# A change to a kernel

A Trainium2 kernel in Tile. Each change is traced through the code before it is run; then its result is given, and at the end why.

## The inputs

The reference program's inputs, by name, type and shape:

~~~text
x: float32 [16, 256, 320]
ctx_2048: float32 [16, 256, 512]
fside_S_0: float32 [256]
L0_xattn_Wq: float32 [320, 320]
L0_xattn_Wk: float32 [512, 320]
L0_xattn_Wv: float32 [512, 320]
L0_xattn_Wk_ip: float32 [512, 320]
L0_xattn_Wv_ip: float32 [512, 320]
L0_xattn_Wout: float32 [320, 320]
L0_xattn_bout: float32 [320]
L1_xattn_W_q: float32 [320, 320]
L1_xattn_W_k: float32 [512, 320]
L1_xattn_W_v: float32 [512, 320]
L1_xattn_W_k_ip: float32 [512, 320]
L1_xattn_W_v_ip: float32 [512, 320]
L1_xattn_W_out: float32 [320, 320]
L1_xattn_b_out: float32 [320]
~~~

## The kernel

This version passes the check below. Parts that the changes do not touch are left out, as marked.

~~~python
from contextlib import ExitStack
import concourse.bass as bass
import concourse.tile as tile
from concourse import mybir
from concourse.masks import make_identity
from concourse._compat import with_exitstack
F32 = mybir.dt.float32
FR = mybir.dt.float32r
AF = mybir.ActivationFunctionType
ALU = mybir.AluOpType
AX = mybir.AxisListType
PSUM = bass.MemoryType.PSUM
DRAM = bass.MemoryType.DRAM
B = 16
S = 256
H = 20
HP = 24
D = 16
CP = 384
E = 512
T0 = 77
NIP = 4
BI = B * NIP
T1 = S - NIP
DUP = S // 2 - NIP
SCALE = 0.25
EPS2 = 1e-24
NG = H // 4
# ... lines 29 to 34 stand in the diff
def RAMP(t):
    return t if t < -5 or t > 3 else (t + 5) * 0.375
PINNED = {getattr(mybir.EngineType, e) for e in ("PE",)}
BANKS = {"T": 2, "P": 1, "X": 3}
@with_exitstack
def xattn2(
    ctx: ExitStack,
    tc: tile.TileContext,
    xT_d: bass.AP,
    cT_d: bass.AP,
    cip_d: bass.AP,
    cipT_d: bass.AP,
    mk_d: bass.AP,
    wq0_d: bass.AP,
    wk0_d: bass.AP,
    wki0_d: bass.AP,
# ... lines 51 to 56 left out
    wki1_d: bass.AP,
# ... lines 58 to 65 left out
    out_d: bass.AP,
):
    nc = tc.nc
    f = lambda ap: ap.bitcast(F32)
    mm = nc.tensor.matmul
    def dma(out, in_):
        nc.sync.dma_start(*(f(ap) if ap.dtype == FR else ap for ap in (out, in_)))
    const = ctx.enter_context(tc.tile_pool(name="const", bufs=1))
    dram = ctx.enter_context(tc.tile_pool(name="dram", bufs=1, space=DRAM))
    ps = ctx.enter_context(tc.tile_pool(name="ps", bufs=2, space=PSUM))
    sb = ctx.enter_context(tc.tile_pool(name="sb", bufs=2))
    def bank(tag="X"):
# ... lines 78 to 84 stand in the diff
        size = 1
        for d in shape[1:]:
            size *= d
        if tag not in slots:
            slots[tag] = [0, dtype] + [const_tile([128, max(size, words.get(tag, 0))], f"{tag}_{i}", dtype) for i in range(bufs)]
        n, kind, *ring = slots[tag]
        assert kind == dtype and len(ring) == bufs, tag
        slots[tag][0] += 1
        t = ring[n % bufs][: shape[0], :size]
        names = "abcd"[: len(shape) - 1]
        if len(names) > 1:
            t = t.rearrange(f"p ({' '.join(names)}) -> p {' '.join(names)}", **dict(zip(names, shape[1:])))
# ... lines 97 to 103 stand in the diff
    make_identity(nc, ident)
    ident_r = const_tile([128, 128], "ident_r", FR)
    nc.scalar.copy(ident_r, ident)
    tmask = const_tile([128, 7], "tmask")
    dma(tmask, tmask_d)
    anchors = {}
    def queued(inst, *behind):
        for other in behind or [anchors.get(inst.ins.engine)]:
            if other is not None:
                tc.add_manual_dep(
                    inst.ins, other.ins.name, mybir.DependencyInfo(mybir.DependencyClass.NoSync, mybir.DependencyReason.DATA), reason="order"
                )
        return inst
    def anchor(inst):
        anchors[inst.ins.engine] = inst
# ... lines 119 to 126 stand in the diff
            if len(tags) > 1:
                new = () if i else range(len(parts))
            else:
                new = range(i + 1 if i else 0, min(i + 2, len(parts)))
            if i:
                halves(*ahead.pop(0), eng, wait)
            for j in new:
                src, hi, lo = parts[j]
                raw = buf(tags[j // 2 % len(tags)], [128, 512], bufs=2)
                shape = src.shape
                raw = raw[:, : shape[1]] if len(shape) == 2 else raw.rearrange("p (k n) -> p k n", k=shape[1])
                dma(raw, src)
                ahead.append((hi, lo, raw))
# ... lines 140 to 157 stand in the diff
            while sum(w[3] == tag for w in waiting) == rings[tag]:
                halves(*waiting.pop(0)[:3])
            raw = buf(tag, [128, 512], bufs=rings[tag])
            raw = raw[:, : src.shape[1]] if len(src.shape) == 2 else raw.rearrange("p (k n) -> p k n", k=src.shape[1])
            dma(raw, src)
            waiting.append((hi, lo, raw, tag))
        for w in waiting:
            halves(*w[:3])
    def prod(out, lhs, rhs, kt):
        terms = [(k, a, b) for k in range(kt) for a, b in ((0, 0), (0, 1), (1, 0))]
        first = last = None
        for i, (k, a, b) in enumerate(terms):
# ... lines 170 to 175 stand in the diff
            src = cT_d[:, b * S : (b + n) * S].rearrange("(k p) t -> p k t", p=128)[:, k : k + 3 - n]
            ct = buf("cta" if n == 1 or k < 2 else "ctb", [128, 2, 512], FR, bufs=SIZES["CTA" if n == 1 or k < 2 else "CTB"], name="ct")
            split = lambda t: t.rearrange("p (k t) -> p k t", t=n * S)
            parts.append((src, split(ct[:, 0]), split(ct[:, 1])))
            tiles.append(ct)
        yield from in_turn(parts, wait, "rawc raw" if b == 2 and n == 2 else "rawc", nc.gpsimd if wait and b != 2 else nc.vector)
        if n == 2:
            return lambda s, k: tiles[k][:, s].rearrange("p (b t) -> p b t", b=2)
        return lambda s, k: tiles[k // 2][:, s, (k % 2) * S : (k % 2 + 1) * S]
# ... lines 185 to 211 stand in the diff
        + [(rows(wvi0_d, k), wvit[k // 2][:, 0, k % 2], wvit[k // 2][:, 1, k % 2], ("rawc", "raw")[k % 2]) for k in range(4)],
# ... lines 213 to 219 stand in the diff
    dma(ind0, ind0_d)
    ind0r = buf("mt", [8, S], FR, name="ind0r")[:2]
    nc.scalar.copy(ind0r, ind0)
    for i in range(SIZES["NR"]):
        nc.gpsimd.memset(f(ks[i]), 0.0)
        nc.gpsimd.memset(f(qs[i]), 0.0)
        dma(ks[i][XROW + T0 : KS0], ind0r.unsqueeze(1).to_broadcast([2, 4, S]))
    V0W, V1W = 17, 22
    vr = [buf("vr", [128, 3, H * V0W + 16], bufs=3) for i in range(3)]
    vcols = lambda v, w: v[:, :, : H * w].rearrange("p t (h e) -> p t h e", e=w)
    for v in vr:
        nc.gpsimd.memset(v, 0.0)
        for t in range(2):
            nc.vector.tensor_scalar_add(
                vcols(v, V0W)[:, t, :, 16], vcols(v, V0W)[:, t, :, 16], tmask[:, t : t + 1]
            )
        nc.vector.memset(vcols(v, V0W)[:, 2, :, 16], 1.0)
    mk = const_tile([128, 8], "mk")
    bo = const_tile([128, 2, 3], "bo")
    zone = const_tile([128, 32], "zone")
# ... lines 240 to 252 stand in the diff
            tiles = context(2 * c, 2, 0.25)
            yield next(tiles)
            get("v0", 2 * c - 1)
# ... lines 256 to 290 stand in the diff
        yield
    def values0_(b):
        ct, i = ct0[b // 2], b % 2
        V = vr[(b + 2) % 3]
        for t, (w,), lo, sc in ((0, wv0, 0, tmask[:, 0:1]), (1, wvi0, 0, tmask[:, 1:2]), (2, wvi0, 128, 1.0)):
            vp = bank()[:, :320]
            prod(vp, lambda s, k: ct(s, k)[:, i, lo : lo + 128], lambda s, k: w(s, k), 4)
            nc.scalar.activation(
                vcols(V, V0W)[:, t, :, 0:16], vp.rearrange("p (h d) -> p h d", d=D), AF.Copy, scale=sc
            )
            yield
        return V
    def tokens0(b):
        ct, i = ct0[b // 2], b % 2
        M = buf("M", [T0, 2, S], FR, bufs=SIZES["M"])
        nc.gpsimd.memset(f(M[:, :, :T0]), 0.0)
        gp = bank()
        lo = 64
        prod(gp[:T0, : S - lo], lambda s, k: ct(s, k)[:, i, :T0], lambda s, k: ct(s, k)[:, i, lo:S], 4)
        src = gp[:T0, T0 - lo : S - lo]
        nc.scalar.activation(M[:, 0, T0:], src, AF.Copy, scale=0.5)
        nc.vector.scalar_tensor_tensor(M[:, 1, T0:], src, 0.5, f(M[:, 0, T0:]), op0=ALU.mult, op1=ALU.subtract)
        yield
        return M
    w1, v1t, gmt = {}, [], []
    def weights1():
        cipn = buf("rawc", [128, 512], bufs=2, name="cipn")[:BI]
        dma(cipn, cip_d)
        hop = w1["hop"] = dram.tile([128, CP], F32, name="hop")
        dma(hop, bmask_d)
        yield
        sq = buf("rawc", [128, 512], bufs=2, name="sq")[:BI]
        nc.vector.tensor_mul(sq, cipn, cipn)
        nrm = rn[:BI, 0:1]
        nc.vector.tensor_reduce(nrm, sq, axis=AX.X, op=ALU.add)
        yield
        nc.vector.tensor_scalar_max(nrm, nrm, EPS2)
        nc.gpsimd.memset(rn[:BI, 1:2], -0.5)
        nc.gpsimd.tensor_tensor(nrm, nrm, rn[:BI, 1:2], op=ALU.pow)
        yield
        dg = buf("rawc", [128, 512], bufs=2, name="dg")[:BI]
        nc.vector.memset(dg[:, BI : BI + 128], 1.0)
        nc.vector.tensor_scalar_mul(dg[:, :BI], ident[:BI, :BI], nrm)
        yield
        rp = bank()
        mm(rp[:, :BI], dg[:, BI : BI + 128], dg[:, :BI], start=True, stop=True)
        nc.vector.tensor_copy(rn, rp[:, :BI])
        cip = w1["cip"] = buf("kst", [128, 2, 4, BI], FR, bufs=SIZES["KST"], name="cip")
        raw = buf("rawc", [128, 4, BI], bufs=2, name="cipT")
        dma(raw, cipT_d.rearrange("(k p) n -> p k n", p=128))
        yield
        halves(cip[:, 0], cip[:, 1], raw, nc.vector, True)
# ... lines 343 to 353 stand in the diff
        cip = w1["cip"]
        wv = w1["wv"] = buf("wC", [128, 2, 4, H * D + NIP], FR)
        parts = [(wv1_d[k * 128 : (k + 1) * 128], wv[:, 0, k, : H * D], wv[:, 1, k, : H * D]) for k in range(4)]
        yield from in_turn(parts, 0.3, "rawc")
        wvi1 = yield from weights_by_column(wvi1_d, 0.3, "rawc")
        vip = buf("rawc", [128, 512], bufs=2, name="vip")[:BI, :CP]
        for m in range(3):
            ms = slice(m * 128, m * 128 + 128)
            vp = bank()[:BI, :128]
            prod(vp, lambda s, k: cip[:, s, k], lambda s, k: wvi1(s, k, ms), 4)
            nc.vector.tensor_copy(vip[:, ms], vp)
            yield
        ind1 = buf("M", [2, 2, S], FR, bufs=SIZES["M"], name="ind")
        nc.scalar.activation(ind1, ident[:2, :2].unsqueeze(2).to_broadcast([2, 2, S]), AF.Copy, scale=-1.0)
        w1["ind"] = ind1
        w1["bmask"] = f(buf("kb", [128, CP], FR, name="bmask"))
        dma(w1["bmask"], w1["hop"])
        dma(vipd, vip)
        for i in range(2):
# ... lines 373 to 375 left out
            nc.vector.tensor_scalar_add(vcols(v, V1W)[:, 1, :, 16], vcols(v, V1W)[:, 1, :, 16], tmask[:, 2:3])
            v1t.append(v)
        yield
    def weights2():
        wq.append((yield from weights(wq1_d, "wE", tmask[:, 3:4], 0.3, "rawc")))
    def weights4(l):
        wo.append((yield from weights((wo0_d, wo1_d)[l], "wF", tmask[:, 4:5], (0.1, 0.3)[l], "rawc")))
    def weights3():
        gm = buf("vr", [128, 3 * (H * V0W + 16)], FR, bufs=3, name="gm")
        gm = gm[:, : 7 * 128].rearrange("p (g n) -> p g n", n=128)
        nc.gpsimd.memset(f(gm), 0.0)
        gmt.append(gm)
        yield
        if len(gmt) == 2:
            one, two = [buf("rs", [128, 2 * S], bufs=2, name="one") for i in range(2)]
            w1["vb"], w1["mhalf"] = one[:, :CP], one[:, CP : CP + NG * 8]
            w1["pT"], w1["pip"] = two[:, :S], two[:, S:].rearrange("p (f c) -> p f c", c=32)
            nc.vector.memset(w1["mhalf"], -0.5)
            nc.gpsimd.memset(w1["pip"], 0.0)
    ct1, doubled = {}, {}
# ... lines 396 to 408 stand in the diff
        wv = w1["wv"]
        two = [buf("tph", [128, 2, S], FR, bufs=2, name="two") for i in range(2)]
        twice = doubled[b] = lambda k: two[k // 2][:, k % 2, :T1]
        for k in range(4):
            nc.gpsimd.tensor_copy(wv[:, :, k, H * D :], f(ct(slice(None), k)[:, :, T1:]))
        for k in range(4):
            nc.scalar.activation(twice(k), f(ct(1, k)[:, :T1]), AF.Copy, scale=2.0)
        yield
    def tokens1(b):
        ct = ct1[b]
        V, G, wv = v1t[b % 2], gmt[b % 2], w1["wv"]
        vc = vcols(V, V1W)
        tm = tmask[:, 2:3]
        twice = doubled[b]
        rnb = rn[:, 4 * b : 4 * b + 4].unsqueeze(1).to_broadcast([128, H, NIP])
        for t, lo, sc in ((0, 0, 1.0), (1, DUP, tm)):
            vp = bank()[:, : H * D + NIP]
            prod(vp, lambda s, k: ct(s, k)[:, lo : lo + 128], lambda s, k: wv[:, s, k], 4)
            nc.scalar.activation(
                vc[:, t, :, 0:16], vp[:, : H * D].rearrange("p (h d) -> p h d", d=D), AF.Copy, scale=sc
            )
            ip = vp[:, H * D :].unsqueeze(1).to_broadcast([128, H, NIP])
# ... lines 431 to 435 left out
        for t, lo in ((0, 0), (1, DUP)):
# ... lines 437 to 440 left out
            if t == 0:
                across = buf("sp", [128, 128], bufs=2, name="across")
                nc.gpsimd.memset(across[:, :4], 0.0)
                nc.scalar.copy(G[:, 0, :], g[:, 0:128])
                nc.scalar.copy(G[:, 1, 4:], g[:, 128:T1])
                nc.vector.tensor_sub(G[:, 4, :], g[:, 0:128], f(G[:, 0, :]))
                nc.vector.tensor_sub(across[:, 4:], g[:, 128:T1], f(G[:, 1, 4:]))
            else:
                nc.scalar.activation(G[:, 2, :], g[:, 0:128], AF.Copy, scale=tm)
                nc.scalar.activation(G[:, 3, 4:], g[:, 128:T1], AF.Copy, scale=tm)
# ... lines 451 to 453 left out
                nc.vector.scalar_tensor_tensor(
                    G[:, 6, 4:], g[:, 128:T1], tm, f(G[:, 3, 4:]), op0=ALU.mult, op1=ALU.subtract
# ... lines 456 to 458 left out
                nc.vector.tensor_add(G[:, 5, :], g[:, S : S + 128], f(G[:, 5, :]))
            yield
        return V, G
    def split(src, neg, eng, tag):
        hl = buf(tag, [128, 5, S], FR)
        order = queued if tag == "hq" else lambda inst: inst
        order(nc.scalar.copy(hl[:, 0:3], src))
        order(eng.tensor_sub(hl[:, 3:5], src[:, 0:2], f(hl[:, 0:2])))
        order(nc.vector.scalar_tensor_tensor(hl[:, 2], f(hl[:, 2]), neg, src[:, 2], op0=ALU.mult, op1=ALU.add))
        return hl
    def project(l, w, a, evac):
# ... lines 470 to 491 stand in the diff
        return x
    def queries0(b):
        x = x0 if b == 0 else load(xT_d[b], "xq")
        yield
        xs = split(x, tmask[:, 5:6], nc.gpsimd if b else nc.vector, "hq")
        yield
# ... lines 498 to 504 stand in the diff
        tps = []
        for t in range(2):
            sf = bank()
            for k in range(3):
                qt = lambda h: qh[:, h, k, t * 128 : (t + 1) * 128]
                for h in range(2):
                    mm(sf[:, : 2 * NT].rearrange("p (s n) -> p s n", s=2), qt(h), kt[:, k], start=k + h == 0, stop=k + h == 3)
            sp = buf("sp", [128, T0], bufs=2)
            nc.scalar.copy(sp, sf[:, NT : NT + T0])
            nc.vector.tensor_add(sp, sp, sf[:, :T0])
            mz = buf("mx", [128, 2], bufs=2)
            mx, zs = mz[:, 0:1], mz[:, 1:2]
            nc.vector.tensor_reduce(mx, sp, axis=AX.X, op=ALU.max)
            nc.vector.tensor_scalar_mul(mx, mx, -SCALE)
            tps.append((sp, mx, sp, zs))
            yield
        for sp, mx, tp, zs in tps:
            nc.scalar.activation(tp, sp, AF.Exp, bias=mx, scale=SCALE, accum_out=zs)
        yield
        for sp, mx, tp, zs in tps:
# ... lines 525 to 527 left out
        tpp = bank()
        for t in range(2):
            nc.tensor.transpose(tpp[:T0, t * 128 : (t + 1) * 128], tps[t][2], ident)
        tph = buf("tph", [T0, 2, S], FR, bufs=2)
        nc.scalar.copy(tph[:, 0], tpp[:T0, :S])
        nc.vector.tensor_sub(tph[:, 1], tpp[:T0, :S], f(tph[:, 0]))
        yield
        rs = buf("rs", [128, 2, S], bufs=2)
        rp = bank().rearrange("p (t q) -> p t q", t=2)
        for t in range(2):
            mm(rp[:, t], mh[:, 0, t * 128 : (t + 1) * 128], tph[:, 1], start=True, stop=False)
            mm(rp[:, t], mh[:, 1, t * 128 : (t + 1) * 128], tph[:, 0], start=False, stop=True)
        nc.scalar.activation(rs, rp, AF.Exp, scale=SCALE)
        yield
        return qd, tph, rs, mh
    QK, P, W, R = {}, {}, {}, {}
# ... lines 544 to 555 stand in the diff
                    dma(Q[XROW : XROW + T0], tph[:, 0:1].to_broadcast([T0, 4, S]))
                else:
                    dma(K[XROW : XROW + T0, :, T0:], mh[:, 0:1, T0:].to_broadcast([T0, 4, S - T0]))
    def stacks1(k):
        b, g = divmod(k - NS, NG)
        n = 2 * SIZES["NR"]
        i = ((NS - SIZES["NR"]) % SIZES["NR"]) * 2 + (k - NS) % n
        Q, K = QK[k] = [x[i // 2 % SIZES["NR"]][:, 2 * (i % 2) : 2 * (i % 2) + 2] for x in (qs, ks)]
        get("k1", b)
# ... lines 565 to 575 stand in the diff
        if t == 0:
            maxes[k] = buf("mn", [128, 2, 4, 2], FR, bufs=2)
        mn = maxes[k]
        sp = scores()
        for h in range(4):
            mm(sp[:, h], Q[: XROW + T0, h, t * 128 : (t + 1) * 128], K[: XROW + T0, h], start=True, stop=True)
        nc.vector.tensor_reduce(mn[:, t, :, 0], sp[:, :, :T0], axis=AX.X, op=ALU.max)
        anchor(nc.vector.tensor_reduce(mn[:, t, :, 1], sp[:, :, T0:], axis=AX.X, op=ALU.max))
    def maxima0(k, queue=nc.scalar):
        Q, mn = QK[k][0], maxes[k]
        mp = bank()
        for t in range(2):
            mm(mp[:8, t * 128 : (t + 1) * 128], mn[:, t].rearrange("p h a -> p (h a)"), ident_r, start=True, stop=True)
        mt = buf("mt", [8, S], FR)
        nc.scalar.copy(mt, mp[:8, :S])
        for h in range(4):
            issues[k] = queue.dma_start(f(Q[XROW + T0 : KS0, h]), f(mt[2 * h : 2 * h + 2]))
    def turned0(k, t):
        rs = get("s0", k // NG)[2]
        Q, K = QK[k]
        for p in range(2):
            if t == 0:
                P[k, p] = buf("P", [128, 2, 2, S], bufs=SIZES["NP"])
        st = [bank("T").rearrange("p (h t) -> p h t", h=2) for p in range(2)]
# ... lines 600 to 608 left out
    def attend0(k):
        b, g = divmod(k, NG)
        v, pv = get("v0", b), bank("P")
# ... lines 612 to 638 left out
    def settle0(b, g, pv):
        hn = hsn
        nt = buf("nt", [128, 2, 8, 32], bufs=2)
        nc.vector.transpose(nt.rearrange("p a f c -> p (a f c)"), pv)
        rz = pv[:, :16].rearrange("p (a f) -> p a f", a=2)
        nc.vector.reciprocal(rz, nt[:, :, :, 16])
        nc.vector.tensor_mul(rz[:, 1], rz[:, 1], mk)
        tmp = buf("tmp", [128, 2, 8, 16], bufs=2)
        nc.vector.tensor_mul(tmp, nt[:, :, :, 0:16], rz.unsqueeze(3).to_broadcast([128, 2, 8, 16]))
        nc.gpsimd.tensor_add(hn[:, g // 2, :, g % 2], tmp[:, 0], tmp[:, 1])
        if g == NG - 1:
            nc.gpsimd.tensor_copy(hn[:, 2, :, 1], hn[:, 2, :, 0])
            later(0.45, lambda: gather(0, b))
    def gather(l, b):
        n = l * B + b - 1
        while n >= 0 and ("taken", n) not in results:
            step((f"c{n // B}", n % B))
        hT = buf("hT", [128, 3, S])
        for p in range(3):
            nc.vector.transpose(hT[:, p], hsn[:, p].rearrange("p f r d -> p (f r d)"))
        results["gathered", l, b] = hT
        return hT
    def finish(l, b, hT, resid, extra=None):
        if extra is not None:
            yield from extra(hT)
        if l:
            yield
        hh = split(hT, tmask[:, 6:7], nc.vector, "ho")
        results["taken", l * B + b] = True
# ... lines 668 to 676 stand in the diff
    def image_scores(k, t, sp):
        b, g = divmod(k - NS, NG)
        if (g, t) == (0, 0):
            image[b] = buf("sq", [128, 2, 4, NG * NIP], bufs=2)
        sq = image[b]
        nc.vector.tensor_copy(sq[:, t, :, NIP * g : NIP * (g + 1)], sp[:, :, T1:S])
        if (g, t) == (NG - 1, 1):
            sd = dram.tile([128, 2, 4, NG * NIP], F32, tag="sd", name="sd", bufs=2)
            dma(sd, sq)
            later(0.6, lambda: image_out(b, sd))
    def image_out(b, sd):
# ... lines 688 to 694 stand in the diff
        if a:
            if t == 0:
                maxes[k + 2] = buf("mn", [128, 4, 4], FR, bufs=2)[:, :2]
            sp = scores()
        def turned():
            for j in range(2):
                for u in range(2):
                    rows = slice(64 * u, 64 * u + KS1)
                    mm(st[u][:, j], c[1][rows, j, lo : lo + 128], c[0][rows, j], start=True, stop=True)
        def plain():
            for j in range(2):
                for u in range(2):
                    rows = slice(64 * u, 64 * u + XROW)
                    mm(sp[:, 2 * u + j], a[0][rows, j, t * 128 : (t + 1) * 128], a[1][rows, j], start=True, stop=True)
            image_scores(k + 2, t, sp)
            anchor(nc.vector.tensor_reduce(maxes[k + 2][:, t], sp[:, :, :T1], axis=AX.X, op=ALU.max))
        if c:
            st = [bank("T").rearrange("p (h t) -> p h t", h=2) for u in range(2)]
            lo = (0, DUP)[t]
# ... lines 714 to 721 left out
    def maxima1(k):
        Q, mn = QK[k][0], maxes[k]
# ... lines 724 to 726 left out
        mt = buf("mt", [8, S], FR)[:4].unsqueeze(1)
        nc.scalar.copy(mt[:, 0], mp[:4, :S])
        for u in range(2):
            nc.scalar.dma_start(
                f(Q[64 * u + XROW : 64 * u + KS1]), f(mt[2 * u : 2 * u + 2].to_broadcast([2, 2, S]))
            )
    def rounded1(k, u):
        R[k, u] = buf("ctb", [128, 2, 2, S], FR, bufs=SIZES["CTB"], name="ph")
        W[k, u] = buf("wB", [128, 2, 2, S], bufs=SIZES["WB"], name="wt")
        for t in range(2):
            nc.scalar.activation(R[k, u][:, t], P[k, u][:, t], AF.Copy, scale=0.5)
            anchor(nc.gpsimd.tensor_sub(W[k, u][:, t], P[k, u][:, t], f(R[k, u][:, t])))
    blocks = (((0, 0), (2, 1), (4, 0), (5, 1)), ((1, 0), (3, 1), (6, 1)))
    def norm1(k, u, n):
        gm = get("t1", k // NG - B)[1]
        yp = bank().rearrange("p (h t) -> p h t", h=2)
        for i, (gb, kt) in enumerate(blocks[n]):
            mm(yp, gm[:, gb], R[k, u][:, kt], start=i == 0, stop=i == len(blocks[n]) - 1)
        nc.vector.tensor_mul(W[k, u][:, n], yp, W[k, u][:, n])
    def attend1(k):
        pv = bank("P")
        ours, before = k < 2 * NS, k > NS
        if ours:
            b, g = divmod(k - NS, NG)
            v = get("t1", b)[0]
            for n in range(2):
                for s in range(4):
                    h = V1W * (4 * g + s)
# ... lines 755 to 768 stand in the diff
        mine = k < 2 * NS
        yield lambda: both1(k, 0)
        yield lambda: (attend0 if k == NS else attend1)(k - 1)
        yield lambda: both1(k, 1)
        yield lambda: maxima(k + 1)
        if last:
            yield lambda: norm1(last, 0, 0)
        yield 0.33
        if last:
            yield lambda: norm1(last, 0, 1)
        if mine:
            yield lambda: rounded1(k, 0)
        yield lambda: stacks(k + LEAD)
        if last:
            yield lambda: norm1(last, 1, 0)
        yield 0.67
        if last:
            yield lambda: norm1(last, 1, 1)
# ... lines 787 to 790 left out
    def settle1(k, pv):
        hn = hsn
        b, g = divmod(k - NS, NG)
# ... lines 794 to 812 left out
    def image_softmax(b, lo=0, hi=NG):
        gs, n = slice(lo, hi), hi - lo
        nt, si = norms[b][:, gs], image[b]
# ... lines 816 to 867 left out
    def open1(b):
# ... lines 869 to 873 left out
        qh, qd = yield from queries(1, xs)
        return qd
    results, tasks, clock, delayed = {}, {}, [-99.0], []
    def task(key, times, make, *needs):
        tasks[key] = [times, 0, make, needs, len(tasks)]
# ... lines 879 to 890 left out
    def get(*key):
        while key not in results:
            step(key)
        return results[key]
# ... lines 895 to 913 left out
    FIRST = {"k0": [-1, 0.2, 0.6, 0.6, 1, 1.2, 1.6, 1.6, 2, 2.2, 2.6], "s0": [-1, -1, -1, -1, -1, 0.2, 0.6]}
    for c in range(B // 2):
        n, k = 10 * c, [("k0", c)] if c else []
        task(("k0", c), FIRST["k0"] if c == 1 else shifted(n, -14.4, -13.3, -13, -12.4, -12, -11.4, -10.8, -9.8, -9.4, -8.8, -8.4), (lambda c=c: keys0(c)) if c else keys_first,
             *([("w4", 0)] if c > 1 else []))
        task(("q0", 2 * c), shifted(n, -11.8, -11, -10, -9, -8), lambda b=2 * c: queries0(b))
        task(("q0", 2 * c + 1), shifted(n, -4.4, -4, -3, -2.8, -2), lambda b=2 * c + 1: queries0(b))
        task(("m0t", 2 * c), shifted(n, -7.4), lambda b=2 * c: tokens0(b), *k)
        task(("m0t", 2 * c + 1), shifted(n, -4.8), lambda b=2 * c + 1: tokens0(b), *k)
        task(("v0", 2 * c), shifted(n, -7, -5.4, -5), lambda b=2 * c: values0_(b), *k)
        task(("v0", 2 * c + 1), shifted(n, -4, -3.8, -3.4), lambda b=2 * c + 1: values0_(b), *k)
        for b, t in ((2 * c, (-7.4, -6.4, -6, -5.4, -5, -4.4, -3.4)), (2 * c + 1, (-2.4, -1.8, -1.4, -1, -0.8, 0, 1.2))):
            task(("s0", b), FIRST["s0"] if b == 1 else shifted(n, *t), lambda b=b: semantic0(b), ("q0", b), ("m0t", b))
            task(("c0", b), shifted(5 * b, *((6, 7.6, 8, 8.2) if b % 2 == 0 else (6, 7.2, 8.2, 9.2) if b < B - 1 else (7, 7.67, 8, 8.67))), lambda b=b: close0(b), ("gathered", 0, b), ("w4", 0))
    for b in range(B):
        n = NS + 5 * b
        task(("k1", b), shifted(n, -7, -6.67, -6.33, -5.67, -5, -4.67), lambda b=b: keys1(b), ("w2",), *([("t1", b - 1)] if b else []), *([("w4", 1)] if b > 2 else []))
        task(("t1", b), shifted(n, -3.67, -3, -2.67, -2.33, -2), lambda b=b: tokens1(b), ("k1", b), ("w3", b % 2))
        task(("o1", b), shifted(n, -7.67, -7, -6.67, -5.33, -4.33, -4), lambda b=b: open1(b), ("w7",), ("c0", b), *([("o1", b - 1)] if b else []))
        task(("i1", b), shifted(n, 6.67, 6.67, 6.67, 7.33, 7.33, 7.67, 7.67, 8, 8.33), lambda b=b: image_softmax(b, NG - 1 if b == B - 1 else 0), ("gathered", 1, b), ("taken", B + b - 1), *([("i1a",)] if b == B - 1 else []))
        task(("c1", b), shifted(n + (1.67 if b > B - 3 else 0), 8.67, 8.67, 8.67, 8.67, 9, 10, 11.67, 13), lambda b=b: close1(b), ("i1", b), ("w4", 1))
    task(("i1a",), [2 * NS + 0.1], lambda: image_softmax(B - 1, 0, NG - 1), ("i1", B - 2))
# ... lines 936 to 942 stand in the diff
        task(("w3", i), [NS - 4 + 5 * i], weights3)
    task(("w4", 0), [2.6, 2.8, 3, 3.2], lambda: weights4(0), ("k0", 1))
    task(("w4", 1), spread(NS + 4, 0.33, 4), lambda: weights4(1), ("c0", B - 1))
    def stacks(k):
        if 0 <= k < 2 * NS:
            (stacks0 if k < NS else stacks1)(k)
    def ahead(k, t):
        if k < NS:
            score0(k, t)
        else:
            both1(k - 2, t)
# ... lines 954 to 956 left out
    def begin():
        parts = lambda *keys: [step(key) for key in keys if key in tasks]
        k0, q0, s0, m0, q1 = ("k0", 0), ("q0", 0), ("s0", 0), ("m0t", 0), ("q0", 1)
        parts(k0, k0, k0, q0, q0, q1, q0, q0, q0)
        get(*q0)
        get(*m0)
        parts(s0, s0, s0, s0, s0)
        stacks0(0, "M")
        stacks0(1, "M")
        parts(k0, k0, k0, s0, q1, q1, q1, q1)
# ... lines 967 to 1070 left out
~~~

## The check

Each version is built for the chip and then run in the instruction-level simulator with its race detector on. The run must end, and the outputs must be finite and agree with the reference within bounds. A version can fail by a data race, a semaphore race, a deadlock, NaN or inf, wrong values, a read of memory that it has not written, or a refusal by the build. The simulator fills memory that was never written with NaN and refuses most reads of bytes that still belong to an earlier tile. Tile gives a tile its slot at its first write; tiles of one tag take their slots in the order in which the code first writes them, while other ready work may be reordered; a deadlock over slots is found when the kernel is built. The race detector takes semaphore waits and drains, with what follows from them, as order. Queue order serves between TensorE's matmuls and transposes, except in the row-tile case below; on another engine it does not order a compute instruction's write after an earlier compute instruction's read, whatever the distance. It also counts as data races, when nothing orders them, two engines on one PSUM bank and 32-partition quadrant, reads included; two matmuls from different row tiles of one tiling mode into one bank and quadrant; and two Pool instructions in which different Q7 cores both read or both write the same 16 partitions, the cores being counted from each operand's start partition. A wait on an engine's compute instruction covers its earlier compute instructions. Most reads of SBUF or PSUM bytes last written under another tensor's name are refused, padding included.

## Change 1, to the kernel above

~~~diff
--- before.py
+++ after.py
@@ -29,6 +29,7 @@
 KS0 = 127
 KS1 = 50
 XROW = 48
+CH = H * D
 SIZES = dict(RAW=2, KST=2, NP=4, NR=4, CTA=2, CTB=2, WB=4, M=2)
 NS = B * NG
 LEAD = 4
@@ -78,7 +79,7 @@
         return ps.tile([128, 512], F32, tag=tag, name=tag, bufs=BANKS[tag])
     def scores():
         return ps.tile([128, 1024], F32, tag="S", name="S", bufs=1).rearrange("p (h t) -> p h t", h=4)
-    words, slots = {"ctb": 1024, "cta": 1024, "raw": 512, "rawc": 512, "kb": 1152, "si": 256, "sp": 128, "wC": 2 * 4 * (H * D + NIP), "mt": S, "mx": 2, "tmp": (NG + 1) * 48, "kst": 4 * S, "rs": 2 * S, "P": 4 * S}, {}
+    words, slots = {"ctb": 1024, "cta": 1024, "raw": 512, "rawc": 512, "both": 2 * (S - T0), "kb": 936, "si": 256, "sp": 128, "wC": 2 * 4 * (H * D + NIP), "mt": S, "mx": 2, "tmp": (NG + 1) * 48, "kst": 4 * S, "rs": 2 * S, "P": 4 * S}, {}
     def buf(tag, shape, dtype=F32, bufs=1, name=None):
         if tag in ("wB", "wD", "vr", "raw"):
             return sb.tile(shape, dtype, tag=tag, name=name or tag, bufs=bufs)
@@ -97,7 +98,7 @@
         return t
     def const_tile(shape, tag, dtype=F32):
         return const.tile(shape, dtype, tag=tag, name=tag)
-    kd = [dram.tile([B // 2, 3, CP, 2, S], F32, name="kd0"), dram.tile([B, 3, CP, 1, S], F32, name="kd1")]
+    kd = [dram.tile([B // 2, 3, CH, 2, S], F32, name="kd0"), dram.tile([B, 3, CH, 1, S], F32, name="kd1")]
     vipd = dram.tile([BI, CP], F32, name="vipd")
     x1d = dram.tile([B, CP, S], F32, name="x1d")
     ident = const_tile([128, 128], "ident")
@@ -119,8 +120,27 @@
         return inst
     def halves(hi, lo, src, eng=nc.vector, loaded=False):
         order = queued if loaded else lambda inst: inst
+        if len(hi.shape) != len(src.shape):
+            src = src.rearrange("p (d h) -> p d h", d=D)[:, :, :H]
         order(nc.scalar.copy(hi, src))
-        order(eng.tensor_sub(lo, src, f(hi)))
+        for to, *at in lo if isinstance(lo, list) else [(lo,)]:
+            at = (slice(None), *at)
+            order(eng.tensor_sub(to, src[at], f(hi)[at]))
+    def rounded(w, heads=True):
+        hi, last, lo = w[:, :CH], w[:, CH : CH + 64], w[:, CH + 64 :]
+        if not heads:
+            return hi, [(lo[:, :256], slice(0, 256)), (last, slice(256, CH))]
+        view = lambda t: t.rearrange("p (d h) -> p d h", h=H)
+        return view(hi), [
+            (view(lo), slice(0, 13)),
+            (last[:, :4], 12, slice(16, H)),
+            (view(last[:, 4:]), slice(13, D)),
+        ]
+    def columns(s, m):
+        at = m * 128 if not s else CH + 64 + m * 128
+        return slice(at, at + 128)
+    def rows(w, k):
+        return w[k * 128 : (k + 1) * 128]
     def in_turn(parts, wait, tag="raw", eng=nc.vector):
         ahead, parts, tags = [], list(parts), tag.split()
         for i in range(len(parts) + 1):
@@ -140,18 +160,23 @@
             if wait:
                 yield
     def weights(w_d, tag, half=None, wait=0, raw="raw"):
-        rows, n = w_d.shape
-        kt = rows // 128
-        w = buf(tag, [128, 2, kt, n], FR)
-        yield from in_turn([(w_d[k * 128 : (k + 1) * 128], w[:, 0, k], w[:, 1, k]) for k in range(kt)], wait, raw)
+        n = w_d.shape[1]
+        kt = w_d.shape[0] // 128
+        w = buf(tag, [128, kt, 2 * CH + 4], FR)
+        heads = tag != "wF"
+        yield from in_turn([(rows(w_d, k)[:, : n if heads else CH], *rounded(w[:, k], heads)) for k in range(kt)], wait, raw)
         if half is not None:
-            nc.vector.tensor_scalar_mul(w[:, 1, 2], f(w[:, 1, 2]), half)
-        return lambda s, k, m=slice(None): w[:, s, k, m]
+            nc.vector.tensor_scalar_mul(w[:, 2, CH:], f(w[:, 2, CH:]), half)
+        return lambda s, k, m: w[:, k, columns(s, m)]
     def weights_by_column(w_d, wait=0, raw="raw"):
         parts = [buf("wB", [128, 2, 4, 128], FR, bufs=SIZES["WB"]) for m in range(3)]
         src = w_d.rearrange("(k p) n -> p k n", p=128)
         yield from in_turn([(src[:, :, m * 128 : (m + 1) * 128], w[:, 0], w[:, 1]) for m, w in enumerate(parts)], wait, raw)
         return lambda s, k, m: parts[m.start // 128][:, s, k]
+    def weights_by_row(w_d, wait=0, raw="raw"):
+        parts = [buf("wB", [128, 2 * CH + 4], FR, bufs=SIZES["WB"]) for k in range(4)]
+        yield from in_turn([(rows(w_d, k), *rounded(w)) for k, w in enumerate(parts)], wait, raw)
+        return lambda s, k, m: parts[k][:, columns(s, m)]
     def all_halves(jobs, rings):
         waiting = []
         for src, hi, lo, tag in jobs:
@@ -170,6 +195,21 @@
             last = mm(out, lhs(a, k), rhs(b, k), start=i == 0, stop=i == len(terms) - 1)
             first = first or last
         return first, last
+    def prod_m(out, w, m, rhs, kt):
+        if m < 2:
+            prod(out, lambda s, k: w(s, k, m), rhs, kt)
+            return out
+        for i in range(2 * kt):
+            mm(out, w(0, i // 2, 2), rhs(i % 2, i // 2), start=i == 0, stop=i == 2 * kt - 1)
+        return out
+    def evacuate(hi, lo, out, m):
+        if m < 2:
+            return halves(hi, lo, out)
+        hi, lo = hi[:64], lo[:64]
+        both = buf("both", list(hi.shape), bufs=2)
+        nc.scalar.copy(both, out[64:])
+        nc.vector.tensor_add(both, out[:64], both)
+        halves(hi, lo, both)
     def context(b, n, wait=0):
         tiles, parts = [], []
         for k in range(0, 4, 3 - n):
@@ -185,27 +225,25 @@
     ct = [buf(t, [128, 2, 512], FR, bufs=2, name="ct") for t in ("cta", "cta", "ctb", "ctb")]
     ctx0 = [(cT_d[k * 128 : (k + 1) * 128, : 2 * S], ct[k][:, 0], ct[k][:, 1]) for k in range(4)]
     ct0 = {0: lambda s, k, tiles=ct: tiles[k][:, s].rearrange("p (b t) -> p b t", b=2)}
-    wkt = buf("wA", [128, 2, 4, CP], FR)
-    wk0 = lambda s, k, m=slice(None): wkt[:, s, k, m]
-    wqt = buf("wE", [128, 2, 3, CP], FR)
-    wkit = [buf("wB", [128, 2, 4, 128], FR, bufs=SIZES["WB"]) for m in range(3)]
-    wki0 = lambda s, k, m: wkit[m.start // 128][:, s, k]
-    rows = lambda w, k: w[k * 128 : (k + 1) * 128]
+    wkt = buf("wA", [128, 4, 2 * CH + 4], FR)
+    wk0 = lambda s, k, m: wkt[:, k, columns(s, m)]
+    wqt = buf("wE", [128, 3, 2 * CH + 4], FR)
+    wkit = [buf("wB", [128, 2 * CH + 4], FR, bufs=SIZES["WB"]) for k in range(4)]
+    wki0 = lambda s, k, m: wkit[k][:, columns(s, m)]
     RINGS = {"P": SIZES["NP"], "raw": SIZES["RAW"], "rawc": 2}
     all_halves(
         [job for k in range(4) for job in (
-            (*ctx0[k], ("rawc", "raw")[k // 2]), (rows(wk0_d, k), wkt[:, 0, k], wkt[:, 1, k], "P"))],
+            (*ctx0[k], ("rawc", "raw")[k // 2]), (rows(wk0_d, k), *rounded(wkt[:, k]), "P"))],
         RINGS,
     )
     x0 = buf("xq", [128, 3, S])
     dma(x0, xT_d[0].rearrange("(k p) t -> p k t", p=128))
-    wki_src = wki0_d.rearrange("(k p) n -> p k n", p=128)
     all_halves(
-        [(rows(wq0_d, k), wqt[:, 0, k], wqt[:, 1, k], ("rawc", "raw")[k // 2]) for k in range(3)]
-        + [(wki_src[:, :, m * 128 : (m + 1) * 128], w[:, 0], w[:, 1], "P") for m, w in enumerate(wkit)],
+        [(rows(wq0_d, k), *rounded(wqt[:, k]), ("rawc", "raw")[k // 2]) for k in range(3)]
+        + [(rows(wki0_d, k), *rounded(w), "P") for k, w in enumerate(wkit)],
         RINGS,
     )
-    nc.vector.tensor_scalar_mul(wqt[:, 1, 2], f(wqt[:, 1, 2]), tmask[:, 3:4])
+    nc.vector.tensor_scalar_mul(wqt[:, 2, CH:], f(wqt[:, 2, CH:]), tmask[:, 3:4])
     wvt, wvit = buf("wC", [128, 2, 4, 320], FR), [buf("wD", [128, 2, 2, 320], FR, bufs=2) for j in range(2)]
     all_halves(
         [(rows(wv0_d, k), wvt[:, 0, k], wvt[:, 1, k], ("rawc", "raw")[k % 2]) for k in range(4)]
@@ -213,7 +251,7 @@
         RINGS,
     )
     wv0, wvi0 = [lambda s, k: wvt[:, s, k]], [lambda s, k: wvit[k // 2][:, s, k % 2]]
-    wq, wo = [lambda s, k, m=slice(None): wqt[:, s, k, m]], []
+    wq, wo = [lambda s, k, m: wqt[:, k, columns(s, m)]], []
     qs = [const_tile([128, 4, S], f"qs{i}", FR) for i in range(SIZES["NR"])]
     ks = [const_tile([128, 4, S], f"ks{i}", FR) for i in range(SIZES["NR"])]
     ind0 = buf("raw", [128, 512], bufs=SIZES["RAW"], name="ind0")[:2, :S]
@@ -240,13 +278,15 @@
     nc.vector.memset(zone, 0.0)
     nc.vector.memset(zone[:, 21:22], 1.0)
     hsn = const_tile([128, 3, 8, 2, 16], "hsn")
+    nc.gpsimd.memset(f(buf("q", [128, 2, 3, S], FR))[64:, :, 2], 0.0)
     rn = const_tile([128, BI], "rn")
     kip = const_tile([128, 2, 3, BI], "kip", FR)
     def keys_out(d, m, kst, b=slice(None)):
-        rows = slice(m * 128, (m + 1) * 128)
+        rows = slice(m * 128, min(m * 128 + 128, CH))
+        n = rows.stop - rows.start
         for r, s in ((slice(0, 2), 0), (slice(2, 3), 1)):
-            src = kst[:, s, b].rearrange("p b t -> p (b t)").unsqueeze(1)
-            dma(d[r, rows, b].rearrange("r p b t -> p r (b t)"), src.to_broadcast([128, r.stop - r.start, src.shape[2]]))
+            src = kst[:n, s, b].rearrange("p b t -> p (b t)").unsqueeze(1)
+            dma(d[r, rows, b].rearrange("r p b t -> p r (b t)"), src.to_broadcast([n, r.stop - r.start, src.shape[2]]))
     kts = {}
     def keys0(c):
         if c not in ct0:
@@ -256,35 +296,35 @@
             get("m0t", 2 * c - 1)
             ct0[c] = yield from tiles
         ct = ct0[c]
-        kt = kts[c] = buf("kb", [128, 3, 2, 2, 96], FR, name="kt")
+        kt = kts[c] = buf("kb", [128, 3, 2, 2, T0 + 1], FR, name="kt")
         for m in range(3):
-            ms = slice(m * 128, (m + 1) * 128)
             kst = buf("kst", [128, 2, 2, S], FR, bufs=SIZES["KST"])
-            for w, lo, hi, a, z in ((wk0, 0, 96, 0, T0), (wki0, T0 - 1, S, T0, S)):
+            for w, lo, hi, a, z in ((wk0, 0, T0 + 1, 0, T0), (wki0, T0 - 1, S, T0, S)):
                 kp = bank()[:, : 2 * (hi - lo)].rearrange("p (b t) -> p b t", b=2)
-                prod(kp, lambda s, k: w(s, k, ms), lambda s, k: ct(s, k)[:, :, lo:hi], 4)
-                halves(kst[:, 0, :, a:z], kst[:, 1, :, a:z], kp[:, :, a - lo : z - lo])
+                prod_m(kp, w, m, lambda s, k: ct(s, k)[:, :, lo:hi], 4)
+                n = 64 if m == 2 else 128
+                evacuate(kst[:, 0, :, a:z], kst[:, 1, :, a:z], kp[:, :, a - lo : z - lo], m)
                 if a:
                     keys_out(kd[0][c], m, kst)
                 else:
-                    nc.gpsimd.tensor_copy(kt[:, m, :, :, :T0], f(kst[:, :, :, :T0]))
+                    nc.gpsimd.tensor_copy(kt[:n, m, :, :, :T0], f(kst[:n, :, :, :T0]))
                 yield
     def keys_first():
         ct = ct0[0]
         kst = [buf("kst", [128, 2, 2, S], FR, bufs=SIZES["KST"]) for i in range(2)]
         kst.append(buf("ho", [128, 5 * S], FR)[:, : 4 * S].rearrange("p (s b t) -> p s b t", s=2, b=2))
-        kt = kts[0] = buf("kb", [128, 3, 2, 2, 96], FR, name="kt")
+        kt = kts[0] = buf("kb", [128, 3, 2, 2, T0 + 1], FR, name="kt")
         nc.gpsimd.memset(f(kt), 0.0)
-        for w, lo, hi, a, z in ((wk0, 0, 96, 0, T0), (wki0, T0 - 1, S, T0, S)):
+        for w, lo, hi, a, z in ((wk0, 0, T0 + 1, 0, T0), (wki0, T0 - 1, S, T0, S)):
             for m in range(3):
-                ms = slice(m * 128, (m + 1) * 128)
                 kp = bank()[:, : 2 * (hi - lo)].rearrange("p (b t) -> p b t", b=2)
-                prod(kp, lambda s, k: w(s, k, ms), lambda s, k: ct(s, k)[:, :, lo:hi], 4)
-                halves(kst[m][:, 0, :, a:z], kst[m][:, 1, :, a:z], kp[:, :, a - lo : z - lo])
+                prod_m(kp, w, m, lambda s, k: ct(s, k)[:, :, lo:hi], 4)
+                n = 64 if m == 2 else 128
+                evacuate(kst[m][:, 0, :, a:z], kst[m][:, 1, :, a:z], kp[:, :, a - lo : z - lo], m)
                 if a:
                     keys_out(kd[0][0], m, kst[m], slice(0, 1))
                 else:
-                    nc.gpsimd.tensor_copy(kt[:, m, :, :, :T0], f(kst[m][:, :, :, :T0]))
+                    nc.gpsimd.tensor_copy(kt[:n, m, :, :, :T0], f(kst[m][:n, :, :, :T0]))
                 yield
         for m in range(3):
             keys_out(kd[0][0], m, kst[m], slice(1, 2))
@@ -343,11 +383,10 @@
         yield
     def weights7():
         cip = w1["cip"]
-        wki1 = yield from weights_by_column(wki1_d, 0.3, "rawc")
+        wki1 = yield from weights_by_row(wki1_d, 0.3, "rawc")
         for m in range(3):
-            kp = bank()[:, :BI]
-            prod(kp, lambda s, k: wki1(s, k, slice(m * 128, m * 128 + 128)), lambda s, k: cip[:, s, k], 4)
-            halves(kip[:, 0, m], kip[:, 1, m], kp)
+            kp = prod_m(bank()[:, :BI], wki1, m, lambda s, k: cip[:, s, k], 4)
+            evacuate(kip[:, 0, m], kip[:, 1, m], kp, m)
             yield
         w1["k"] = yield from weights(wk1_d, "wA", None, 0.3, "rawc")
     def weights6():
@@ -396,13 +435,12 @@
     def keys1(b):
         ct = ct1[b] = yield from context(b, 1, 0.3)
         for m in range(3):
-            ms = slice(m * 128, (m + 1) * 128)
             kst = buf("kst", [128, 2, 2, S], FR, bufs=SIZES["KST"]).rearrange("p s b t -> p (s b t)")
             kst = kst[:, : 2 * S].rearrange("p (s b t) -> p s b t", s=2, b=1)
-            kp = bank()[:, :T1]
-            prod(kp, lambda s, k: w1["k"](s, k, ms), lambda s, k: ct(s, k)[:, :T1], 4)
-            halves(kst[:, 0, 0, :T1], kst[:, 1, 0, :T1], kp)
-            nc.gpsimd.tensor_copy(kst[:, :, 0, T1:], f(kip[:, :, m, 4 * b : 4 * b + 4]))
+            kp = prod_m(bank()[:, :T1], w1["k"], m, lambda s, k: ct(s, k)[:, :T1], 4)
+            n = 64 if m == 2 else 128
+            evacuate(kst[:, 0, 0, :T1], kst[:, 1, 0, :T1], kp, m)
+            nc.gpsimd.tensor_copy(kst[:n, :, 0, T1:], f(kip[:n, :, m, 4 * b : 4 * b + 4]))
             keys_out(kd[1][b], m, kst)
             if m < 2:
                 yield
@@ -470,22 +508,33 @@
         terms = [(s, k, t) for k in range(2) for s, t in ((0, k), (0, 3 + k), (1, k))] + [(0, 2, 2), (1, 2, 2)]
         for m in range(3):
             pp = bank()[:, :S]
-            for i, (s, k, t) in enumerate(terms):
-                mm(pp, w(s, k, slice(m * 128, (m + 1) * 128)), a[:, t], start=i == 0, stop=i == len(terms) - 1)
+            if m < 2:
+                for i, (s, k, t) in enumerate(terms):
+                    mm(pp, w(s, k, m), a[:, t], start=i == 0, stop=i == len(terms) - 1)
+            else:
+                for t in (0, 3, 1, 4, 2):
+                    mm(pp, w(0, t % 3, 2), a[:, t], start=t == 0, stop=t == 2)
             evac(m, pp)
             yield
     def queries(l, a):
         qh = buf("q", [128, 2, 3, S], FR)
         def evac(m, pp):
-            nc.scalar.copy(qh[:, 0, m], pp)
-            nc.vector.tensor_sub(qh[:, 1, m], pp, f(qh[:, 0, m]))
-        yield from project(l, wq[l], a, evac)
-        qd = dram.tile([3, CP, S], F32, tag=f"qd{l}", name=f"qd{l}", bufs=2)
+            evacuate(qh[:, 0, m], qh[:, 1, m], pp, m)
+        qd = dram.tile([3, CH, S], F32, tag=f"qd{l}", name=f"qd{l}", bufs=2)
+        steps = project(l, wq[l], a, evac)
+        for m in range(2):
+            next(steps)
+            yield
         for r, s in ((0, 0), (1, 1), (2, 0)):
-            dma(qd[r].rearrange("(m p) t -> p m t", p=128), qh[:, s])
+            dma(qd[r, :256].rearrange("(m p) t -> p m t", p=128), qh[:, s, :2])
+        next(steps)
+        for r, s in ((slice(0, 3, 2), 0), (slice(1, 2), 1)):
+            to = qd[r, 256:].rearrange("r p t -> p r t")
+            dma(to, qh[:64, s, 2].unsqueeze(1).to_broadcast(list(to.shape)))
+        yield
         return qh, qd
-    def stack_rows(d):
-        return d.rearrange("r (d h) t -> (r d) h t", h=HP)
+    def stack_rows(d, g):
+        return d[:, :CH].rearrange("r (d h) t -> (r d) h t", h=H)[:, 4 * g : 4 * g + 4]
     def load(src, tag):
         x = buf(tag, [128, 3, S])
         dma(x, src.rearrange("(k p) t -> p k t", p=128))
@@ -498,7 +547,7 @@
         return (yield from queries(0, xs))
     def semantic0(b):
         qh, qd = get("q0", b)
-        NT = 96
+        NT = T0 + 1
         kt = kts[b // 2][:, :, :, b % 2]
         yield
         mh = get("m0t", b)
@@ -544,12 +593,11 @@
     def stacks0(k, parts="KQTM"):
         b, g = divmod(k, NG)
         Q, K = QK[k] = qs[k % SIZES["NR"]], ks[k % SIZES["NR"]]
-        hs = slice(4 * g, 4 * g + 4)
         for part in parts:
             if part == "K":
-                dma(K[0:XROW], stack_rows(kd[0][b // 2][:, :, b % 2])[:, hs])
+                dma(K[0:XROW], stack_rows(kd[0][b // 2][:, :, b % 2], g))
             elif part == "Q":
-                dma(Q[0:XROW], stack_rows(get("q0", b)[1])[:, hs])
+                dma(Q[0:XROW], stack_rows(get("q0", b)[1], g))
             elif g < SIZES["NR"]:
                 tph, mh = get("s0", b)[1::2] if part == "T" else (None, get("m0t", b))
                 if part == "T":
@@ -565,11 +613,11 @@
         qd = get("o1", b)
         for u in range(2):
             rows = slice(64 * u, 64 * u + XROW)
-            hs = slice(4 * g + u, 4 * g + u + 3, 2)
+            hs = slice(2 * u, 2 * u + 2)
             if k - NS < n:
                 dma(K[64 * u + XROW : 64 * u + KS1], w1["ind"])
-            dma(K[rows], stack_rows(kd[1][b][:, :, 0])[:, hs])
-            dma(Q[rows], stack_rows(qd)[:, hs])
+            dma(K[rows], stack_rows(kd[1][b][:, :, 0], g)[:, hs])
+            dma(Q[rows], stack_rows(qd, g)[:, hs])
     maxes, issues = {}, {}
     def score0(k, t):
         Q, K = QK[k]
@@ -668,9 +716,14 @@
         yield
         y = resid
         def evac(m, pp):
+            n = 128 if m < 2 else 64
             nc.vector.scalar_tensor_tensor(
-                y[:, m], pp, bo[:, l, m : m + 1], resid[:, m], op0=ALU.add, op1=ALU.add
+                y[:n, m], pp[:n], bo[:n, l, m : m + 1], resid[:n, m], op0=ALU.add, op1=ALU.add
             )
+            if m == 2:
+                nc.vector.tensor_add(y[:64, 2], y[:64, 2], pp[64:])
+                if l == 0:
+                    nc.scalar.copy(y[64:, 2], y[:64, 2])
         yield from project(l, wo[l], hh, evac)
         return y
     image = {}
@@ -688,7 +741,7 @@
         si = image[b] = buf("si", [128, 8, NG * NIP], bufs=3)
         for s in range(4):
             for u in range(2):
-                dma(si[32 * s : 32 * s + 32, 4 * u : 4 * u + 4], sd[:, u, 2 * (s % 2) + s // 2].rearrange("(a r) x -> r a x", r=32))
+                dma(si[32 * s : 32 * s + 32, 4 * u : 4 * u + 4], sd[:, u, s].rearrange("(a r) x -> r a x", r=32))
     def both1(k, t):
         a = k + 2 < 2 * NS and QK[k + 2]
         c = NS <= k < 2 * NS and QK[k]
@@ -755,14 +808,14 @@
                     mm(
                         pv[32 * s : 32 * s + 32, :S],
                         v[:, n, h : h + 32],
-                        P[k, s % 2][:, n, s // 2],
+                        P[k, s // 2][:, n, s % 2],
                         start=n == 0,
                         stop=n == 1 and not before,
                     )
         if before:
             for n in range(2):
                 for s in range(4):
-                    mm(pv[32 * s : 32 * s + 32, :S], zone, W[k - 1, s % 2][:, n, s // 2], start=n == 0 and not ours, stop=n == 1)
+                    mm(pv[32 * s : 32 * s + 32, :S], zone, W[k - 1, s // 2][:, n, s % 2], start=n == 0 and not ours, stop=n == 1)
         settle1(k, pv)
     def slot1(k):
         last = k - 1 if NS < k <= 2 * NS else None
@@ -936,7 +989,7 @@
     spread = lambda t, d, n: [t + d * i for i in range(n)]
     thirds = lambda n, t: [t + i // 3 + (0.2, 0.6, 1.0)[i % 3] for i in range(n)]
     task(("w1",), [58.2] + thirds(6, 59), weights1)
-    task(("w7",), thirds(13, 62), weights7, ("w1",), ("k0", B // 2 - 1))
+    task(("w7",), thirds(14, 62), weights7, ("w1",), ("k0", B // 2 - 1))
     task(("w6",), thirds(13, 67), weights6, ("w7",), *[(x, c) for c in range(B) for x in ("v0", "m0t")])
     task(("w2",), [71.6, 72, 72.2, 72.6, 73], weights2, ("q0", B - 1), ("w6",))
     for i in range(2):
~~~

### Trace

1. The hunks in order.
 - `CH = 320` is added. `words` gains "both" (358) and "kb" shrinks from 1152 to 936.
 - `kd` and `qd` lose 64 padding rows.
 - `halves` accepts a list of low parts; `rounded` and `columns` are new, and `rows` moves up from the prologue.
 - `weights` packs each row tile into 644 columns (tags wA, wE, wF); `weights_by_row` uses four wB tiles.
 - `prod_m` and `evacuate` are new, for the third block.
 - The prologue loads wkt, wqt and wkit in the new layout.
 - A memset is added on "q"; `keys_out`, `keys0`, `keys_first`, `weights7` and `keys1` restrict block 2 to 64 partitions.
 - `project`, `queries`, `stack_rows` and the evac in `finish` follow.
 - The head pairing in `stacks1`, `image_out` and `attend1` becomes 2u+j.
 - w7 has 14 times.

2. Column map. `rounded` gives hi = 0..319, last = 320..383 and lo = 384..643 (260 columns). `columns(0, 2)` is 256..383: 64 high columns, then the 64 low columns of the same channels. `columns(1, 0)` is 384..511 and `columns(1, 1)` is 512..639. With heads, `(view(lo), slice(0, 13))` covers 13·20 = 260 channels. `last[:, :4]` takes d=12, h=16..19, which is channels 256..259, and `view(last[:, 4:])` takes 260..319. Low channel 256+i therefore sits at 320+i, which is right, and every column 0..643 is written.

3. Shapes in `halves`. The raw tile is [128, 384] and hi is [128, 16, 20], so the ranks differ and `src.rearrange(...)[:, :, :H]` gives [128, 16, 20]. At `(12, slice(16, H))`, source and hi both become [128, 4], like `last[:, :4]`. The plain case `[(lo,)]` indexes with `(slice(None),)` and changes nothing. This closes.

4. Without heads (wF). `rounded(w, False)` returns `[(lo[:, :256], slice(0, 256)), (last, slice(256, CH))]`. The writes are hi 0..319, last 320..383 and lo 384..639. Columns 640..643 get no write here. Who reads them? The matmuls stop at 639. The next line of `weights`, however, is `nc.vector.tensor_scalar_mul(w[:, 2, CH:], f(w[:, 2, CH:]), half)`. Its operand is columns 320..643 of row tile 2.

5. Is `half` set for wF? `weights4` calls `weights((wo0_d, wo1_d)[l], "wF", tmask[:, 4:5], ...)`, so it is. Were 640..643 written under that name before? `buf("wF", ...)` makes the const tile `wF_0` of 3·644 words at the first call. The printed lines name wF only in `weights4`, and no memset touches it. Row tile 2 occupies words 1288..1931, so the gap is words 1928..1931 on all 128 partitions, and nothing overlaps them. The first call, ("w4", 0), therefore reads four unwritten words per partition. The old form read `w[:, 1, 2]`, all of it written. The result lands only in 640..643, which no matmul uses, but the read itself is of unwritten bytes.

6. The same multiply on wE. `wqt[:, 2, CH:]` comes from `rounded` with heads, whose lo covers all 260 columns. `weights2` uses "wE", so heads is true there too. Only wF has the gap.

7. `prod_m` for m=2. i=0..7 gives w(0, 0, 2) with rhs(0, 0) and rhs(1, 0), then k=1, 2, 3. Start is at i=0 and stop at i=7, in one bank. Rows 0..63 hold the high products and rows 64..127 the low ones; `evacuate` adds them. In `project`, t = 0, 3, 1, 4, 2 pairs with k = 0, 0, 1, 1, 2, starting at t=0 and stopping at t=2. This closes.

8. `evacuate` operands. `nc.scalar.copy(both, out[64:])` reads PSUM at partition 64 and writes SBUF at 0. The vector add then has one PSUM and one SBUF input, within the Trainium skill's limit of one PSUM tensor input per VectorE instruction (page on PSUM). "both" holds at most 2·179 = 358 words, equal to `words["both"]`. The add follows the copy through `both`, which Tile tracks.

9. Are block 2's partitions 64..127 read unwritten? `semantic0` reads `qh[:, h, k]` in full; the new memset `[64:, :, 2]` zeroes those on the single "q" tile, and `evacuate` writes only `[:64]`. `kt` is zeroed once by `nc.gpsimd.memset(f(kt), 0.0)`, and later copies write `kt[:n, m, :, :, :T0]`, so column 77 and the upper rows stay zero. `keys_out` reads `kst[:n]`; `keys1` copies `kip[:n]`. All close.

10. wB slots. wkit takes all four of WB=4. The next printed users are w7's four tiles, with need ("k0", 7), so the old reads were emitted before. w6 needs w7, and `rounded1` is layer 1. 644 words fit in the 1024-word slot. No cycle over slots appears.

11. DRAM rows. `keys_out` writes 0..127, 128..255 and 256..319; `queries` writes 0..255, then 256..319 for planes 0, 2 and 1. `stack_rows` reads 16·20 = 320 rows per plane, all written. `queries` still yields three times.

12. Heads and residual. `hs = slice(2 * u, 2 * u + 2)` makes slot 2u+j the head of that number. `P[k, s // 2][:, n, s % 2]`, `W[k - 1, s // 2]` and `sd[:, u, s]` agree with it. In `finish`, `y[:64, 2] + pp[64:]` has one SBUF and one PSUM input, and for l=0 the upper half is copied back.

13. Space. wA falls by 1984 bytes, wE and wF by 1488 each and kb by 864, a total of 5824 bytes; "both" adds 2·358·4 = 2864. The total shrinks.

14. Weighing. The build meets no illegal operand in the printed lines, and no ordering was lost. The fault in step 5 is certain on every schedule: the first wF multiply covers columns 640..643, which only the heads layout fills. It comes at slot time about 3, well before any output. The simulator's fill would make those words NaN, so a NaN report is the near alternative; the cause is a read of never-written memory. The forecast is a failure there.

Verdict before the run: it reads memory that it has not written, or goes out of bounds (chance of passing: 8 in 100).

### Result

The version read memory that it had not written, or went out of bounds.

~~~text
RuntimeError: Attempt to read data for sbuf tensor wF_0_1020 (id: 82) accessed memory that's partially uninitialized
~~~

## Trying a fix

Step 5 found this fault: `wF_0_1020` is the const tile `wF_0`, and the message's partial gap is columns 640..643 of row tile 2, inside the operand `f(w[:, 2, CH:])`. A repair need only end that operand at 640; the same slice on `wqt` is filled throughout.

~~~diff
--- before.py
+++ after.py
@@ -167,5 +167,5 @@
         yield from in_turn([(rows(w_d, k)[:, : n if heads else CH], *rounded(w[:, k], heads)) for k in range(kt)], wait, raw)
         if half is not None:
-            nc.vector.tensor_scalar_mul(w[:, 2, CH:], f(w[:, 2, CH:]), half)
+            nc.vector.tensor_scalar_mul(w[:, 2, CH : 2 * CH], f(w[:, 2, CH : 2 * CH]), half)
         return lambda s, k, m: w[:, k, columns(s, m)]
     def weights_by_column(w_d, wait=0, raw="raw"):
~~~

The multiply now covers columns 320..639: all the low columns that `columns` can select, and all of them written with or without heads. For wE the dropped 640..643 only repeat channels 256..259 and feed no matmul. No instruction, slot or space is added. The remaining risk is a second fault that the early stop hid, in layer 1's new head pairing, `evacuate` or a left-out reader; the recount of printed lines shows none. Chance of passing: 86 in 100.

The patched version passed the check.

The run confirms the cause and the patch: the check passes, so no second fault lay behind the first in the simulator; no run of the patched version on a chip is shown. The patch cures the fault: the unwritten words leave the operand instead of being filled. It adds no order and gives up only a scaling of columns 640..643, which no printed matmul reads.

## Why change 1 failed

The deciding rule is the check's refusal of a read of memory that was never written, whatever becomes of the result. By the code, the bad words return only to columns that no printed matmul reads, so by the printed lines no output depends on them; no chip run is shown.

In the starting kernel the low part had a plane of its own, and the multiply's operand `w[:, 1, 2]` was all written by `halves`.

The trace in hindsight. Steps 4 and 5 decided it, and their conclusions hold. One sentence of step 5 is too wide: `weights` also names wF, in `heads = tag != "wF"`, though that line writes no column. Recounted: 2·644 = 1288, 1288 + 640 = 1928, and 1932 words in all; the space sums of step 13 (5824 against 2864 bytes) also hold. Step 14's "at slot time about 3" is a guess: `in_turn` loops four times for three parts and yields after each, so the multiply needs a fifth resume, while ("w4", 0) lists four times and the scheduler's lines are left out. The result does not depend on it. The patched version's pass in the simulator leaves steps 7 to 12 without a failure there; it settles nothing about a chip.

To carry over. When a packed layout has a variant that fills fewer columns, check every read over the tile, an open-ended slice such as `CH:` first, against the columns that each variant has written by then.
